# A change to a kernel

A Trainium2 kernel in raw Bass. Each change is traced through the code before it is run; then its result is given, and at the end why.

## The inputs

From the reference program:

~~~python
kernel_name = 'mk_adaln_ffn_d2_seqx_r8_c5d1bc'
~~~

The reference program's inputs, by name, type and shape:

~~~text
x: float32 [64, 32, 512]
cond_128: float32 [64, 128]
fside_S_0: float32 [32]
L0_cond_W0: float32 [128, 128]
L0_cond_b0: float32 [128]
L0_cond_W1: float32 [128, 128]
L0_cond_b1: float32 [128]
L0_cond_W2: float32 [128, 8]
L0_cond_b2: float32 [8]
L0_cond_weight: float32 [8, 32, 32, 1]
L0_cond_bias_k: float32 [8, 32]
L0_ffn_gate_w: float32 [8, 512]
L0_ffn_base_w: float32 [512, 512]
L0_ffn_base_b: float32 [512]
L0_ffn_lora_A: float32 [8, 16, 512]
L0_ffn_lora_B: float32 [8, 512, 16]
L1_cond_weight: float32 [32, 8, 9]
L1_cond_c_weight: float32 [32, 128]
L1_ffn_router_w: float32 [4, 512]
L1_ffn_A: float32 [4, 16, 512]
L1_ffn_B: float32 [4, 512, 16]
~~~

## The kernel

This version passes the check below. Parts that the changes do not touch are left out, as marked.

~~~python
from contextlib import ExitStack
import concourse.bass as bass
from concourse import mybir
F32 = mybir.dt.float32
F32R = mybir.dt.float32r
ALU = mybir.AluOpType
ACT = mybir.ActivationFunctionType
AX_X = mybir.AxisListType.X
P = 128
G = 4
TG = 4
C = 32
BT = P // C
D = 512
DC = D // P
NB = 64
TT = G * TG
TOK = TG * P
K0 = 8
E0 = 8
E1 = 4
R = 16
ER0 = E0 * R
ER1 = E1 * R
LG = ER0 + E0
PJ = ER1 + E1
QE, QO = 5, 4
NE, NO = QE * PJ, QO * PJ
TAPS = QE + QO
KB = 64 + K0
SCALE0 = 32.0 / 16.0
SCALE1 = 16.0 / 16.0 ** 0.5
A_COND, A_W0, A_W1, A_W2, A_B0, A_B1, A_B2, A_MB, A_N = 0, 64, 192, 320, 328, 329, 330, 338, 466
S_CTX, S_FS, S_BB, S_N = 0, 128, 129, 133
def two_layer_mixer(nc: bass.Bass, xT, early, wrep, lgw, wT, lbT, az, tapw, b1T, side, out):
    with ExitStack() as ctx:
        def sb(name, shape, dt=F32):
            return ctx.enter_context(nc.sbuf_tensor(name, shape, dt))
        def sem(name):
            return ctx.enter_context(nc.semaphore(name))
        ident = sb("ident", [P, P])
        ones = sb("ones", [P, P])
        ones_r = sb("ones_r", [P, P], F32R)
# ... lines 44 to 59 left out
        ZF_CHUNKS = -(-2 * TAPS * PJ // TOK)
# ... lines 61 to 75 left out
        tile_of = sb("tile_of", [NB, TT])
        place = sb("place", [NB, BT])
        place_r = sb("place_r", [NB, BT, C])
        attT = sb("attT", [K0, NB])
        mixT = sb("mixT", [P, TT, BT, C])
        mixbias = sb("mixbias", [P, TT])
        ctxbias = sb("ctxbias", [P, TT])
        lg_sum = sb("lg_sum", [P, LG])
        pj_sum = sb("pj_sum", [P, PJ])
        row_w = sb("row_w", [P, D], F32R)
        row_b = sb("row_b", [96, TOK], F32R)
        base_h = sb("base_h", [P, DC, D], F32R)
        base_l = sb("base_l", [P, DC, D], F32R)
        lb_h = sb("lb_h", [P, D], F32R)
        lb_l = sb("lb_l", [P, D], F32R)
        sw_h = sb("sw_h", [P, 2, NE], F32R)
        sw_l = sb("sw_l", [P, 2, NE], F32R)
        uw_h = sb("uw_h", [P, 2, NE], F32R)
        uw_l = sb("uw_l", [P, 2, NE], F32R)
        vw_h = sb("vw_h", [P, 2, NO], F32R)
# ... lines 96 to 100 left out
        xT_s = sb("xT_s", [P, 2, DC, TOK])
        xTh = sb("xTh", [P, DC, TOK], F32R)
        xTl = sb("xTl", [P, DC, TOK], F32R)
        p0 = sb("p0", [P, TG, D])
# ... lines 105 to 111 left out
        xs_flat = xs[:, :, :, :].rearrange("p a h n -> p (a h n)")
# ... lines 113 to 121 left out
        def x1_parts(i):
            return (x1Th, x1Tl) if i < G - 1 else (xTh, xTl)
        def sum_parts(i):
            return (xsh, xsl) if i < G - 1 else (base_h[:, 0:2, :], base_l[:, 0:2, :])
# ... lines 126 to 129 left out
        def gate_tiles(n, e):
            return dict(top=sb(f"top{n}", [P, TG]),
                        above=above[:, 0:TG * e * 2 * e].rearrange("p (t e s f) -> p t e s f", t=TG, s=2, f=e),
                        eq=eq[:, 0:TG * e * e].rearrange("p (t e f) -> p t e f", t=TG, f=e), rank=sb(f"rank{n}", [P, TG, e]),
                        dif=sb(f"dif{n}", [P, TG, e]), ex=sb(f"ex{n}", [P, TG, e]),
                        kept=sb(f"kept{n}", [P, TG, e]), tot=sb(f"tot{n}", [P, TG]),
                        inv=sb(f"inv{n}", [P, TG]), w=sb(f"w{n}", [P, TG, e]))
        gate0 = gate_tiles(0, E0)
        gate1 = gate_tiles(1, E1)
        ps = ctx.enter_context(nc.psum_tensor("ps", [P, 8, 512], F32))
        Y = (0, 1, 0, 1)
        DLT = (0, 1, 2, 3)
        XLG = (0, 1)
        LGM = (6, 0)
        P0 = (2, 3, 4, 5)
        LWT, PJB, MWT = 6, 7, 7
        RING = (2, 3, 4, 5)
        HID, ATT, LGS, BSUM = 7, 6, 5, 1
        attT_b = ps[0:K0, 6, 0:NB]
        mixb_b = ps[:, 6, 0:NB]
        ctx_b = ps[:, 6, NB:2 * NB]
        attb_b = ps[:, 7, 0:TT * K0]
        psum_b = ps[:, 7, 0:PJ]
        def ring(t, k):
            return RING[(3 * t + "SUV".index(k)) % len(RING)]
        def cols(t):
            return slice(t * P, (t + 1) * P)
        def lg_cols(t):
            return slice(t % 2 * LG, (t % 2 + 1) * LG)
        consts, const_step, place_step, place_ok, warm_ok, zero_ok = (
            sem(n) for n in ("consts", "const_step", "place_step", "place_ok", "warm_ok", "zero_ok"))
        in_early, in_wrep, in_lgw, in_side, in_lb, in_az, in_tap, in_b1 = (
            sem(f"in_{n}") for n in ("early", "wrep", "lgw", "side", "lb", "az", "tap", "b1"))
        in_base = [sem(f"in_base{c}") for c in range(DC)]
        xT_in = [[sem(f"xT_in{a}{c}") for c in range(DC)] for a in range(2)]
        out_done = [sem(f"out_done{c}") for c in range(DC)]
        h1_mm, h1_ok, h2_mm, h2_ok, att_mm, att_max, att_exp, att_inv, att_ok = (
            sem(n) for n in ("h1_mm", "h1_ok", "h2_mm", "h2_ok", "att_mm", "att_max", "att_exp", "att_inv", "att_ok"))
        attb_mm, attT_mm, attT_ok, prod_ok, agg_ok, mix_ok, mixb_mm, mixb_ok, obc_ok, obc_hi, obc_lo = (
            sem(n) for n in ("attb_mm", "attT_mm", "attT_ok", "prod_ok", "agg_ok", "mix_ok",
                             "mixb_mm", "mixb_ok", "obc_ok", "obc_hi", "obc_lo"))
        base_hi, base_lo, lb_hi, lb_lo, dif_ok, suv_hi, suv_lo, tap_hi, tap_lo, b1_hi, b1_lo = (
            sem(n) for n in ("base_hi", "base_lo", "lb_hi", "lb_lo", "dif_ok", "suv_hi", "suv_lo",
                             "tap_hi", "tap_lo", "b1_hi", "b1_lo"))
        lgsum_mm, lgsum_ok, bsum_mm, bsum_hi, bsum_lo, ctx_mm, ctx_ok, pjsum_mm, pjsum_ok, pj_ctx_ok = (
            sem(n) for n in ("lgsum_mm", "lgsum_ok", "bsum_mm", "bsum_hi", "bsum_lo", "ctx_mm", "ctx_ok",
                             "pjsum_mm", "pjsum_ok", "pj_ctx_ok"))
        x_hi, x_lo, xl_mm, xl_ok, p0_mm, p0_ok, lg_mm, lg_ok = (
            sem(n) for n in ("x_hi", "x_lo", "xl_mm", "xl_ok", "p0_mm", "p0_ok", "lg_mm", "lg_ok"))
        gate0_step, dif0_ok, ex0_ok, lw_ok, lwT_mm, lwT_hi, lwT_lo = (
            sem(n) for n in ("gate0_step", "dif0_ok", "ex0_ok", "lw_ok", "lwT_mm", "lwT_hi", "lwT_lo"))
        y_mm, x1_ok, x1_hi, x1_lo, xs_ok, xs_hi, xs_lo = (
            sem(n) for n in ("y_mm", "x1_ok", "x1_hi", "x1_lo", "xs_ok", "xs_hi", "xs_lo"))
        s_mm, u_mm, v_mm, s_ok, ze_ok, zo_ok, ze_hi, zo_hi, ze_lo, zo_lo, z_last = (
            sem(n) for n in ("s_mm", "u_mm", "v_mm", "s_ok", "ze_ok", "zo_ok", "ze_hi", "zo_hi", "ze_lo", "zo_lo", "z_last"))
# ... lines 185 to 187 left out
        MIX_STEPS = (1, 2, 4, 6)
        attb = attb_b.rearrange("p (t k) -> p t k", k=K0)
        def mw_half(where, half, a):
            rows = slice(half * ER1, (half + 1) * ER1)
            if where is ps:
                return ps[rows, MWT, 0:TG // 2 * P].rearrange("p (q n) -> p q n", n=P)
            return mwT[rows, :].rearrange("p (q a n) -> p q a n", a=2, n=P)[:, :, a, :]
        def x1_part(i, n):
            hi, lo = x1_parts(i)
            if i < G - 1:
                return x1T[:, i % 2, :, cols(n)], hi[:, :, cols(n)], lo[:, :, cols(n)]
            return x1T[:, i % 2, n, :], hi[:, n, :], lo[:, n, :]
        def sum_part(i, n):
            hi, lo = sum_parts(i)
            if i < G - 1:
                pair = x1T[:, i % 2, :, cols(n)].rearrange("p (h s) n -> p h s n", s=2)
                return pair[:, :, 0, :], pair[:, :, 1, :], xs[:, n % 2, :, :], hi[:, :, cols(n)], lo[:, :, cols(n)]
            return x1T[:, i % 2, 2 * n, :], x1T[:, i % 2, 2 * n + 1, :], xs_last[:, n, :], hi[:, n, :], lo[:, n, :]
        block = ctx.enter_context(nc.Block())
        @block.sync
        def _(sp):
            def load_xT(g, c):
                sp.dma_start(xT_s[:, g % 2, c, :], xT[g, :, c, :]).then_inc(xT_in[g % 2][c], 16)
# ... lines 211 to 223 left out
            for g in range(G):
                if g + 2 < G:
                    for c in range(DC):
                        sp.wait_ge(x1_ok, DC * g + c + 1)
                        load_xT(g + 2, c)
                if g:
# ... lines 230 to 238 left out
        def _(pool):
            nc.gpsimd.memset(warm[:, :], 0.0).then_inc(warm_ok, 1)
            nc.gpsimd.memset(ident[:, :], 0.0).then_inc(const_step, 1)
            nc.gpsimd.memset(ones_r[:, :].bitcast(F32), 1.0).then_inc(consts, 1)
            pool.wait_ge(const_step, 1)
            nc.gpsimd.affine_select(out=ident[:, :], in_=ident[:, :], compare_op=ALU.not_equal, fill=1.0,
                                    base=0, pattern=[[-1, P]], channel_multiplier=1).then_inc(consts, 1)
            nc.gpsimd.memset(ones[:, :], 1.0).then_inc(consts, 1)
            nc.gpsimd.memset(lower[:, :, :], 1.0).then_inc(const_step, 1)
            pool.wait_ge(const_step, 2)
            nc.gpsimd.affine_select(out=lower[:, :, :], in_=lower[:, :, :], compare_op=ALU.is_gt, fill=0.0,
                                    base=0, pattern=[[1, E0], [-1, E0]], channel_multiplier=0).then_inc(consts, 1)
            nc.gpsimd.memset(mixT[:, :, :, :].rearrange("p t j o -> p (t j o)"), 0.0).then_inc(zero_ok, 1)
            nc.gpsimd.memset(row_b[:, :].bitcast(F32), 0.0).then_inc(zero_ok, 1)
            def bias_rows(g):
                if g == 1:
                    pool.wait_ge(obc_hi, 2)
                    pool.wait_ge(obc_lo, 1)
                elif g:
                    pool.wait_ge(xs_lo, TG * g)
                b0 = g * TG * BT
                nc.gpsimd.tensor_tensor(obc, attT[:, b0:b0 + TG * BT].unsqueeze(2).to_broadcast([K0, TG * BT, C]),
                                        early_s[0:K0, A_MB:A_MB + C].unsqueeze(1).to_broadcast([K0, TG * BT, C]),
                                        ALU.mult).then_inc(obc_ok, 1)
            def context(g):
                nc.gpsimd.tensor_tensor(pj_ctx[:, :, :], pj_sum[:, :].unsqueeze(1).to_broadcast([P, TG, PJ]),
                                        ctxbias[:, TG * g:TG * (g + 1)].unsqueeze(2).to_broadcast([P, TG, PJ]),
                                        ALU.mult).then_inc(pj_ctx_ok, 1)
            def x_low(g, c):
                pool.wait_ge(x_hi, DC * g + c + 1)
                nc.gpsimd.tensor_tensor(xTl[:, c, :], xT_s[:, g % 2, c, :], xTh[:, c, :].bitcast(F32),
                                        ALU.subtract).then_inc(x_lo, 1)
            def z_low(p, t):
                pool.wait_ge(ze_hi, TG * p + t + 1)
                nc.gpsimd.tensor_tensor(zl[:, t, 0:QE, :].rearrange("p k e -> p (k e)"), zf[:, t % 2, 0:NE],
                                        zh[:, t, 0:QE, :].bitcast(F32).rearrange("p k e -> p (k e)"),
                                        ALU.subtract).then_inc(ze_lo, 1)
                pool.wait_ge(zo_hi, TG * p + t + 1)
                nc.gpsimd.tensor_tensor(zl[:, t, QE:TAPS, :].rearrange("p k e -> p (k e)"), zf[:, t % 2, NE:NE + NO],
                                        zh[:, t, QE:TAPS, :].bitcast(F32).rearrange("p k e -> p (k e)"),
                                        ALU.subtract).then_inc(zo_lo, 1)
            def x1_low(i, n):
                pool.wait_ge(x1_hi, TG * i + n + 1)
                full, hi, lo = x1_part(i, n)
                nc.gpsimd.tensor_tensor(lo, full, hi.bitcast(F32), ALU.subtract).then_inc(x1_lo, 1)
            def shifted_low(n, lo, full, hi):
                pool.wait_ge(suv_hi, n)
                nc.gpsimd.tensor_tensor(lo, full, hi.bitcast(F32), ALU.subtract).then_inc(suv_lo, 1)
            pool.wait_ge(in_early, 16)
            pool.wait_ge(attT_ok, 1)
            bias_rows(0)
            pool.wait_ge(in_az, 16)
            nc.gpsimd.tensor_tensor(ue[:, :, :], az_s[:, 0, :, :], az_s[:, 1, :, :], ALU.subtract).then_inc(dif_ok, 1)
            pool.wait_ge(base_lo, DC)
            pool.wait_ge(base_hi, DC)
            nc.gpsimd.tensor_tensor(ud, az_s[:, 0, :, PJ:NE], az_s[:, 1, :, 0:NO], ALU.subtract).then_inc(dif_ok, 1)
            shifted_low(1, sw_l[:, :, :], az_s[:, 1, :, :], sw_h[:, :, :])
            pool.wait_ge(lb_lo, 1)
            pool.wait_ge(dif_ok, 1)
            shifted_low(2, uw_l[:, :, :], ue[:, :, :], uw_h[:, :, :])
            pool.wait_ge(dif_ok, 2)
            shifted_low(3, vw_l[:, :, :], ud, vw_h[:, :, :])
            bias_rows(1)
            for c in range(DC):
                x_low(1, c)
            pool.wait_ge(tap_hi, 1)
            nc.gpsimd.tensor_tensor(tap_l[:, :, :].rearrange("p k c -> p (k c)"), tapw_s,
                                    tap_h[:, :, :].bitcast(F32).rearrange("p k c -> p (k c)"),
                                    ALU.subtract).then_inc(tap_lo, 1)
            pool.wait_ge(b1_hi, 1)
            nc.gpsimd.tensor_tensor(b1_l[:, :], b1T_s, b1_h[:, :].bitcast(F32), ALU.subtract).then_inc(b1_lo, 1)
            pool.wait_ge(lw_ok, 2)
            for t in range(TG):
                x1_low(0, t)
            pool.wait_ge(ctx_ok, 1)
            pool.wait_ge(pjsum_ok, 1)
            pool.wait_ge(mix_ok, BT * G)
            context(0)
            for i in range(1, G):
                p, n = i - 1, i + 1
                if n < G:
                    for c in range(DC):
                        x_low(n, c)
                    for t in range(TG):
                        z_low(p, t)
                        x1_low(i, t)
                    bias_rows(n)
                else:
                    for c in range(DC):
                        x1_low(i, c)
                    for t in range(TG):
                        z_low(p, t)
                pool.wait_ge(pj_ok, i)
                context(i)
            for t in range(TG - 1):
                z_low(G - 1, t)
        @block.scalar
        def _(act):
# ... lines 337 to 339 left out
            def x_high(g, c):
                act.wait_ge(xT_in[g % 2][c], 16 * (g // 2 + 1))
                if g and c == 0:
                    act.wait_ge(p0_mm, TG * g)
                nc.scalar.activation(xTh[:, c, :], xT_s[:, g % 2, c, :], ACT.Copy).then_inc(x_hi, 1)
            def xl_out(g, half):
                act.wait_ge(xl_mm, 2 * g + half + 1)
                if g and half == 0:
                    act.wait_ge(lw_ok, g)
                nc.scalar.activation(lgs[:, 2 * half:2 * half + 2, :].rearrange("p t e -> p (t e)"),
                                     ps[:, XLG[half], 0:2 * LG], ACT.Copy).then_inc(xl_ok, 1)
            def p0_out(g, t):
                act.wait_ge(p0_mm, TG * g + t + 1)
                if g == 0 and t == 0:
                    act.wait_ge(agg_ok, 1)
                nc.scalar.activation(p0[:, t, :], ps[:, P0[t], :], ACT.Copy).then_inc(p0_ok, 1)
            def s_out(p, t):
                act.wait_ge(s_mm, TG * p + t + 1)
                if TG * p + t >= 2:
                    act.wait_ge(zo_ok, TG * p + t - 1)
                nc.scalar.activation(s_sb[:, t % 2, :], ps[:, ring(t, "S"), 0:NE], ACT.Copy).then_inc(s_ok, 1)
            def z_high(p, t):
                act.wait_ge(ze_ok, TG * p + t + 1)
                if p and t == 0:
                    act.wait_ge(pj_mm, p)
                nc.scalar.activation(zh[:, t, 0:QE, :].rearrange("p k e -> p (k e)"), zf[:, t % 2, 0:NE],
                                     ACT.Copy).then_inc(ze_hi, 1)
                act.wait_ge(zo_ok, TG * p + t + 1)
                nc.scalar.activation(zh[:, t, QE:TAPS, :].rearrange("p k e -> p (k e)"), zf[:, t % 2, NE:NE + NO],
                                     ACT.Copy).then_inc(zo_hi, 1)
            def gate_exp(i, g, dif_ok, ex_ok):
                act.wait_ge(dif_ok, i + 1)
                nc.scalar.activation(g["ex"][:, :, :], g["dif"][:, :, :], ACT.Exp).then_inc(ex_ok, 1)
            def lwT_high(i):
                act.wait_ge(lwT_mm, i + 1)
                nc.scalar.activation(lwTh[:, :], ps[:, LWT, :], ACT.Copy).then_inc(lwT_hi, 1)
            def x1_high(i, n):
                if i < G - 1:
                    act.wait_ge(x1_ok, DC * (i + 1))
                    if i:
                        act.wait_ge(v_mm, TG * (i - 1) + n + 1)
                else:
                    act.wait_ge(x1_ok, DC * i + n + 1)
                    act.wait_ge(p0_mm, TG * G)
                full, hi, lo = x1_part(i, n)
                nc.scalar.activation(hi, full, ACT.Copy).then_inc(x1_hi, 1)
            def sums_high(i, n):
                act.wait_ge(xs_ok, TG * i + n + 1)
                even, odd, full, hi, lo = sum_part(i, n)
                nc.scalar.activation(hi, full, ACT.Copy).then_inc(xs_hi, 1)
            def mwT_high(p):
                act.wait_ge(mwT_mm, p + 1)
                for a in range(2):
                    nc.scalar.activation(mw_half(mwT, 0, a), mw_half(ps, a, a), ACT.Copy).then_inc(mwT_hi, 1)
            def bias_high(g):
                act.wait_ge(obc_ok, g + 1)
                if g:
                    act.wait_ge(y_mm, DC * g)
                for r in (0, 64):
                    nc.scalar.activation(row_b[r:r + K0, :], xs_flat[0:K0, :], ACT.Copy).then_inc(obc_hi, 1)
            def mix_place(g):
                act.wait_ge(agg_ok, MIX_STEPS[g])
                for j in range(BT):
                    rows = slice(j * C, (j + 1) * C)
                    nc.scalar.activation(mixT[rows, TG * g:TG * (g + 1), j, :], agg[rows, TG * g:TG * (g + 1), :],
                                         ACT.Copy).then_inc(mix_ok, 1)
            def base_high(c):
                act.wait_ge(in_base[c], 16)
                nc.scalar.activation(base_h[:, c, :], wT_s[:, c, :], ACT.Copy).then_inc(base_hi, 1)
            act.wait_ge(in_early, 16)
            act.wait_ge(h1_mm, 1)
# ... lines 411 to 420 left out
            act.wait_ge(attT_mm, 1)
            nc.scalar.activation(attT[:, :], attT_b, ACT.Copy).then_inc(attT_ok, 1)
            x_high(0, 2)
            x_high(0, 3)
            base_high(0)
            act.wait_ge(lgsum_mm, 1)
            nc.scalar.activation(lg_sum[:, :], ps[:, LGS, 0:LG], ACT.Copy).then_inc(lgsum_ok, 1)
            base_high(1)
            xl_out(0, 0)
# ... lines 430 to 434 left out
            act.wait_ge(in_az, 16)
            nc.scalar.activation(sw_h[:, :, :], az_s[:, 1, :, :], ACT.Copy).then_inc(suv_hi, 1)
            act.wait_ge(zero_ok, 2)
            bias_high(0)
            act.wait_ge(dif_ok, 1)
            nc.scalar.activation(uw_h[:, :, :], ue[:, :, :], ACT.Copy).then_inc(suv_hi, 1)
            act.wait_ge(in_lb, 16)
            nc.scalar.activation(lb_h[:, :], lbT_s, ACT.Copy).then_inc(lb_hi, 1)
            act.wait_ge(dif_ok, 2)
            nc.scalar.activation(vw_h[:, :, :], ud, ACT.Copy).then_inc(suv_hi, 1)
            gate_exp(0, gate0, dif0_ok, ex0_ok)
            act.wait_ge(bsum_mm, 1)
            nc.scalar.activation(row_w[:, :], ps[:, BSUM, :], ACT.Copy).then_inc(bsum_hi, 1)
            act.wait_ge(in_tap, 16)
            nc.scalar.activation(tap_h[:, :, :].rearrange("p k c -> p (k c)"), tapw_s, ACT.Copy).then_inc(tap_hi, 1)
            act.wait_ge(in_b1, 16)
            nc.scalar.activation(b1_h[:, :], b1T_s, ACT.Copy).then_inc(b1_hi, 1)
            for t in range(TG):
                p0_out(0, t)
            lwT_high(0)
            for c in range(DC):
                x_high(1, c)
            xl_out(1, 0)
            xl_out(1, 1)
            for g in range(1, G):
                mix_place(g)
            bias_high(1)
            act.wait_ge(pjsum_mm, 1)
            nc.scalar.activation(pj_sum[:, :], psum_b, ACT.Copy).then_inc(pjsum_ok, 1)
            for t in range(TG):
                x1_high(0, t)
            gate_exp(1, gate0, dif0_ok, ex0_ok)
            p0_out(1, 0)
            p0_out(1, 1)
            sums_high(0, 0)
            sums_high(0, 1)
            p0_out(1, 2)
            lwT_high(1)
            p0_out(1, 3)
            sums_high(0, 2)
            sums_high(0, 3)
            for i in range(1, G - 1):
                p, n = i - 1, i + 1
                for c in range(DC):
                    x_high(n, c)
                for t in range(TG):
                    s_out(p, t)
                    z_high(p, t)
                    x1_high(i, t)
                sums_high(i, 0)
# ... lines 485 to 524 left out
        def _(dve):
            GATE_STEPS = 7
            def gates(i, g, logits, e, scale, step_sem, dif_ok, ex_ok):
                count = [GATE_STEPS * i]
                def step(ins):
                    count[0] += 1
                    ins.then_inc(step_sem, 1)
                    dve.wait_ge(step_sem, count[0])
# ... lines 533 to 553 left out
            def minus(lo, full, hi):
                return nc.vector.tensor_tensor(lo, full, hi.bitcast(F32), ALU.subtract)
            def mix_sum(step, prod, t0, n):
                nc.vector.tensor_tensor(prod, attb[:, t0:t0 + n, :].unsqueeze(2).to_broadcast([P, n, C, K0]),
                                        wrep_s[:, :, :].unsqueeze(1).to_broadcast([P, n, C, K0]),
                                        ALU.mult).then_inc(prod_ok, 1)
                dve.wait_ge(prod_ok, step)
                nc.vector.reduce_sum(agg[:, t0:t0 + n, :], prod, AX_X).then_inc(agg_ok, 1)
            def mix_half(g, half):
                step = MIX_STEPS[g - 1] + half + 1
                dve.wait_ge(agg_ok, step - 1)
                mix_sum(step, prod_half, TG * g + half * TG // 2, TG // 2)
            def logits(i, t):
                dve.wait_ge(lg_mm, TG * i + 2 * (t // 2) + 2)
                if i == 0:
                    dve.wait_ge(lgsum_ok, 1)
                    dve.wait_ge(mixb_ok, 1)
                nc.vector.scalar_tensor_tensor(out=lgs[:, t, :], in0=lg_sum[:, :], scalar=mixbias[:, TG * i + t:TG * i + t + 1],
                                               in1=ps[:, LGM[t // 2], lg_cols(t)], op0=ALU.mult, op1=ALU.add).then_inc(lg_ok, 1)
            def route0(i):
                dve.wait_ge(lg_ok, TG * (i + 1))
                gates(i, gate0, lgs[:, :, ER0:LG], E0, SCALE0, gate0_step, dif0_ok, ex0_ok)
                if i:
                    dve.wait_ge(lwT_mm, i)
                nc.vector.tensor_tensor(lw[:, :, :].rearrange("p t (e r) -> p t e r", r=R),
                                        lgs[:, :, 0:ER0].rearrange("p t (e r) -> p t e r", r=R),
                                        gate0["w"][:, :, :].unsqueeze(3).to_broadcast([P, TG, E0, R]),
                                        ALU.mult).then_inc(lw_ok, 1)
            def lwT_low(i):
                dve.wait_ge(lwT_hi, i + 1)
                minus(lwTl[:, :], ps[:, LWT, :], lwTh[:, :]).then_inc(lwT_lo, 1)
            def bias_low(g):
                dve.wait_ge(obc_hi, 2 * (g + 1))
                minus(row_b[32:32 + K0, :], xs_flat[0:K0, :], row_b[0:K0, :]).then_inc(obc_lo, 1)
            def make_x1(i, c):
                dve.wait_ge(y_mm, DC * i + c + 1)
                dve.wait_ge(xT_in[i % 2][c], 16 * (i // 2 + 1))
                nc.vector.scalar_tensor_tensor(out=x1T[:, i % 2, c, :], in0=ps[:, Y[c], :],
                                               scalar=side_s[:, S_BB + c:S_BB + c + 1], in1=xT_s[:, i % 2, c, :],
                                               op0=ALU.add, op1=ALU.add).then_inc(x1_ok, 1)
            def z_full(p, t):
                dve.wait_ge(s_ok, TG * p + t + 1)
                dve.wait_ge(u_mm, TG * p + t + 1)
                if TG * p + t >= 2:
                    dve.wait_ge(ze_lo, TG * p + t - 1)
                    dve.wait_ge(zo_lo, TG * p + t - 1)
# ... lines 600 to 602 left out
                nc.vector.tensor_tensor(zf[:, t % 2, 0:NE], ps[:, ring(t, "U"), 0:NE], s_sb[:, t % 2, :],
                                        ALU.add).then_inc(ze_ok, 1)
                dve.wait_ge(v_mm, TG * p + t + 1)
                nc.vector.tensor_tensor(zf[:, t % 2, NE:NE + NO], ps[:, ring(t, "V"), 0:NO], s_sb[:, t % 2, 0:NO],
                                        ALU.add).then_inc(zo_ok, 1)
            def route1(p):
                dve.wait_ge(pj_mm, p + 1)
                dve.wait_ge(pj_ctx_ok, p + 1)
                nc.vector.tensor_tensor(pj[:, :, :], ps[:, PJB, 0:TG * PJ].rearrange("p (t e) -> p t e", e=PJ),
                                        pj_ctx[:, :, :], ALU.add).then_inc(pj_ok, 1)
                dve.wait_ge(pj_ok, p + 1)
                gates(p, gate1, pj[:, :, ER1:PJ], E1, SCALE1, gate1_step, dif1_ok, ex1_ok)
# ... lines 615 to 620 left out
            def mwT_low(p):
                for a in range(2):
                    dve.wait_ge(mwT_hi, 2 * p + a + 1)
                    minus(mw_half(mwT, 1, a), mw_half(ps, a, a), mw_half(mwT, 0, a)).then_inc(mwT_lo, 1)
            def make_out(p, c):
                dve.wait_ge(d_mm, DC * p + c + 1)
                if p:
                    dve.wait_ge(out_done[c], 16 * p)
                nc.vector.tensor_tensor(outb[:, c, :], ps[:, DLT[c], :], x1T[:, p % 2, c, :], ALU.add).then_inc(out_ok, 1)
            def sums(i, n):
                if i < G - 1:
                    dve.wait_ge(x1_ok, DC * (i + 1))
                    if n >= 2:
                        dve.wait_ge(xs_lo, TG * i + n - 1)
                    if n == 0:
                        dve.wait_ge(obc_lo, max(i, 1) + 1)
                else:
                    dve.wait_ge(x1_ok, DC * i + 2 * n + 2)
                even, odd, full, hi, lo = sum_part(i, n)
                nc.vector.tensor_tensor(full, even, odd, ALU.add).then_inc(xs_ok, 1)
            def sums_low(i, n):
                dve.wait_ge(xs_hi, TG * i + n + 1)
                even, odd, full, hi, lo = sum_part(i, n)
                minus(lo, full, hi).then_inc(xs_lo, 1)
            def x_low(c):
                dve.wait_ge(x_hi, c + 1)
                minus(xTl[:, c, :], xT_s[:, 0, c, :], xTh[:, c, :]).then_inc(x_lo, 1)
            def base_low(c):
                dve.wait_ge(base_hi, c + 1)
                minus(base_l[:, c, :], wT_s[:, c, :], base_h[:, c, :]).then_inc(base_lo, 1)
# ... lines 651 to 674 left out
            dve.wait_ge(mixb_mm, 1)
            dve.wait_ge(ctx_mm, 1)
            for j in range(BT):
                rows = slice(j * C, (j + 1) * C)
                last = nc.vector.tensor_copy(mixbias[rows, :], mixb_b[rows, j:NB:BT])
            last.then_inc(mixb_ok, 1)
            dve.wait_ge(in_side, 16)
            for j in range(BT):
                rows = slice(j * C, (j + 1) * C)
                last = nc.vector.tensor_scalar(ctxbias[rows, :], ctx_b[rows, j:NB:BT],
                                               side_s[rows, S_FS:S_FS + 1], None, ALU.add)
            last.then_inc(ctx_ok, 1)
            for t in range(TG):
                logits(0, t)
            dve.wait_ge(consts, 4)
            route0(0)
            bias_low(0)
            dve.wait_ge(lb_hi, 1)
            minus(lb_l[:, :], lbT_s, lb_h[:, :]).then_inc(lb_lo, 1)
            dve.wait_ge(bsum_hi, 1)
            minus(row_w[64:96, :], ps[64:96, BSUM, :], row_w[64:96, :]).then_inc(bsum_lo, 1)
            lwT_low(0)
            dve.wait_ge(base_lo, DC)
            mix_sum(2, prods[1], TG, TG)
            mix_half(2, 0)
            mix_half(2, 1)
            dve.wait_ge(suv_lo, 3)
            make_x1(0, 0)
            mix_half(3, 0)
            make_x1(0, 1)
            mix_half(3, 1)
            make_x1(0, 2)
            make_x1(0, 3)
            dve.wait_ge(agg_ok, MIX_STEPS[G - 1])
            bias_low(1)
            for t in range(TG):
                logits(1, t)
            route0(1)
            sums(0, 0)
            sums(0, 1)
            sums_low(0, 0)
            sums(0, 2)
            sums_low(0, 1)
            sums(0, 3)
            lwT_low(1)
            sums_low(0, 2)
            sums_low(0, 3)
            for i in range(1, G - 1):
                p, n = i - 1, i + 1
                for c in range(DC):
                    make_x1(i, c)
                if i == 1:
                    dve.wait_ge(tap_lo, 1)
                    dve.wait_ge(b1_lo, 1)
# ... lines 729 to 785 left out
        def _(pe):
            def keep_busy(bank, n):
                for _ in range(n):
                    nc.tensor.matmul(ps[:, bank, 0:2 * P], ones_r[:, :], ones_r[:, :].unsqueeze(1).to_broadcast([P, 2, P]),
                                     start=True, stop=True)
            def hi_lo(dst, stationary, moving, start=True, stop=True):
                n = len(stationary)
                for c in range(n):
                    (sh, sl), (mh, ml) = stationary[c], moving[c]
                    nc.tensor.matmul(dst, sh, mh, start=start and c == 0, stop=False)
                    nc.tensor.matmul(dst, sh, ml, start=False, stop=False)
                    last = nc.tensor.matmul(dst, sl, mh, start=False, stop=stop and c == n - 1)
                return last
            def mixer(i, t):
                return mixT[:, TG * i + t, :, :].rearrange("p j o -> p (j o)")
            def x_logits(g, half, tiles=(0, 1)):
                if g == 0:
                    pe.wait_ge(in_lgw, 16)
                elif g == 1:
                    if half == 0:
                        pe.wait_ge(lg_ok, TG)
                    else:
                        pe.wait_ge(xl_ok, 2)
                else:
                    pe.wait_ge(x1_ok, DC * (g - 1) + 3 + half)
                for t in (2 * half + a for a in tiles):
                    for c in range(DC):
                        pe.wait_ge(xT_in[g % 2][c], 16 * (g // 2 + 1))
                        last = nc.tensor.matmul(ps[:, XLG[half], lg_cols(t)], xT_s[:, g % 2, c, cols(t)], lgw_s[:, c, :],
                                                start=c == 0, stop=c == DC - 1)
                if tiles[-1]:
                    last.then_inc(xl_mm, 1)
            def mix_logits(i, t):
                pe.wait_ge(xl_ok, 2 * i + t // 2 + 1)
                if i < 2:
                    pe.wait_ge(mix_ok, BT * (i + 1))
                else:
                    pe.wait_ge(mix_ok, BT * G)
                if i and t == 0:
                    pe.wait_ge(lwT_lo, i)
                elif i == 1 and t == 2:
                    pe.wait_ge(x1_ok, DC - 1)
                nc.tensor.matmul(ps[:, LGM[t // 2], lg_cols(t)], mixer(i, t), lgs[:, t, :],
                                 start=True, stop=True).then_inc(lg_mm, 1)
            def x_base(g, t, chunks=range(DC)):
                for c in chunks:
                    pe.wait_ge(x_lo, DC * g + c + 1)
                    if g == 0:
                        pe.wait_ge(base_lo, c + 1)
                    if g == 1 and c == 0:
                        pe.wait_ge(p0_ok, t + 1)
                    elif g > 1 and c == 0:
                        if t == 0:
                            pe.wait_ge(ze_ok, TG * (g - 1))
                            pe.wait_ge(zo_ok, TG * (g - 1))
                    last = hi_lo(ps[:, P0[t], :], [(xTh[:, c, cols(t)], xTl[:, c, cols(t)])],
                                 [(base_h[:, c, :], base_l[:, c, :])], start=c == 0, stop=c == DC - 1)
                if chunks[-1] == DC - 1:
                    last.then_inc(p0_mm, 1)
            def turn_lw(i):
                pe.wait_ge(lw_ok, i + 1)
                for t in range(TG):
                    last = nc.tensor.transpose(ps[:, LWT, cols(t)], lw[:, t, :], ident[:, :])
                last.then_inc(lwT_mm, 1)
            def mix_base(i, c):
                if c >= 2:
                    pe.wait_ge(x1_ok, DC * i + c - 1)
                elif i < 2:
                    pe.wait_ge(lg_ok, TG * (i + 1))
                    pe.wait_ge(x1_ok if i else xl_ok, 4)
                else:
                    pe.wait_ge(out_ok, DC * (i - 2) + c + 1)
                if c == 0:
                    pe.wait_ge(obc_hi, 2 * (i + 1))
                    pe.wait_ge(obc_lo, i + 1)
                nc.tensor.matmul(ps[:, Y[c], :], row_w[0:KB, cols(c)], row_b[0:KB, :], start=True, stop=False)
                for t in range(TG):
                    pe.wait_ge(p0_ok, TG * i + t + 1)
                    nc.tensor.matmul(ps[:, Y[c], cols(t)], p0[:, t, cols(c)], mixer(i, t), start=False, stop=False)
            def experts0(i, c):
                if c == 0:
                    pe.wait_ge(lwT_lo, i + 1)
                    if i == 0:
                        pe.wait_ge(lb_lo, 1)
                hi_lo(ps[:, Y[c], :], [(lb_h[:, cols(c)], lb_l[:, cols(c)])], [(lwTh[:, :], lwTl[:, :])],
                      start=False).then_inc(y_mm, 1)
            def make_y(i):
                for c in range(DC):
                    mix_base(i, c)
                    experts0(i, c)
            def project(p, t):
                if p < G - 1:
                    pe.wait_ge(x1_lo, TG * p + t + 1)
                    pe.wait_ge(xs_lo, TG * p + t + 1)
                else:
                    pe.wait_ge(x1_lo, TG * p + DC)
                    pe.wait_ge(xs_lo, TG * p + 2)
                (sum_h, sum_l), (x1_h, x1_l) = sum_parts(p), x1_parts(p)
                if p == 0 and t == 0:
                    pe.wait_ge(suv_lo, 3)
                if t == 0 and p == G - 1:
                    pe.wait_ge(zo_ok, TG * p - 1)
                elif t == 2:
                    pe.wait_ge(zo_ok, TG * p + 1)
                elif t == 3:
                    pe.wait_ge(zo_ok, TG * p + 2)
                hi_lo(ps[:, ring(t, "S"), 0:NE], [(sum_h[:, h, cols(t)], sum_l[:, h, cols(t)]) for h in range(2)],
                      [(sw_h[:, h, :], sw_l[:, h, :]) for h in range(2)]).then_inc(s_mm, 1)
                if t == 0 and p == G - 1:
                    pe.wait_ge(s_ok, TG * p)
                elif t:
                    pe.wait_ge(s_ok, TG * p + t)
                hi_lo(ps[:, ring(t, "U"), 0:NE], [(x1_h[:, 2 * h, cols(t)], x1_l[:, 2 * h, cols(t)]) for h in range(2)],
                      [(uw_h[:, h, :], uw_l[:, h, :]) for h in range(2)]).then_inc(u_mm, 1)
                if t == 0 and p == G - 1:
                    pe.wait_ge(ze_ok, TG * p)
                elif t:
                    pe.wait_ge(ze_ok, TG * p + t)
                hi_lo(ps[:, ring(t, "V"), 0:NO],
                      [(x1_h[:, 2 * h + 1, cols(t)], x1_l[:, 2 * h + 1, cols(t)]) for h in range(2)],
                      [(vw_h[:, h, :], vw_l[:, h, :]) for h in range(2)]).then_inc(v_mm, 1)
            def taps(p):
                if p == 0:
                    pe.wait_ge(pjsum_ok, 1)
                else:
                    pe.wait_ge(mwT_lo, 2 * p)
                for ready, odd, ks in ((ze_lo, False, range(QE)), (zo_lo, True, range(QE, TAPS))):
                    if p == G - 1:
                        pe.wait_ge(ready, TG * G - 1)
                        pe.wait_ge(z_last, 2 if odd else 1)
                    else:
                        pe.wait_ge(ready, TG * (p + 1))
                    last = hi_lo(ps[:, PJB, 0:TG * PJ], [(tap_h[:, k, :], tap_l[:, k, :]) for k in ks],
                                 [(zh[:, :, k, :], zl[:, :, k, :]) for k in ks], start=not odd, stop=odd)
                last.then_inc(pj_mm, 1)
            def turn_mw(p):
                pe.wait_ge(mw_ok, p + 1)
                for q in range(TG // 2):
                    last = nc.tensor.transpose(ps[:, MWT, q * P:(q + 1) * P],
                                               mw[:, 2 * q:2 * q + 2, :].rearrange("p a e -> p (a e)"), ident[:, :])
                last.then_inc(mwT_mm, 1)
            def experts1(p, c):
                if c == 0:
# ... lines 929 to 970 left out
            nc.tensor.matmul(attb_b, place_r[:, :, :].rearrange("b j c -> b (j c)"),
                             att_d[:, :, :].rearrange("b t k -> b (t k)"), start=True, stop=True).then_inc(attb_mm, 1)
            x_logits(0, 0, (1,))
            x_logits(0, 1)
            pe.wait_ge(attT_ok, 1)
            nc.tensor.matmul(mixb_b, early_s[0:K0, A_MB:A_MB + P], attT[:, :], start=True, stop=True).then_inc(mixb_mm, 1)
            pe.wait_ge(in_side, 16)
            nc.tensor.matmul(ctx_b, side_s[:, S_CTX:S_CTX + P], early_s[:, A_COND:A_COND + NB],
                             start=True, stop=True).then_inc(ctx_mm, 1)
            pe.wait_ge(lgsum_ok, 1)
            for t in range(TG):
                x_base(0, t, (0,))
            for t in range(TG):
                x_base(0, t, (1,))
            pe.wait_ge(mixb_ok, 1)
            pe.wait_ge(ctx_ok, 1)
            for t in range(TG):
                mix_logits(0, t)
            pe.wait_ge(base_lo, DC)
            for n, part in enumerate((base_h, base_l)):
                for c in range(DC):
                    last = nc.tensor.matmul(ps[:, BSUM, :], ones_r[:, :], part[:, c, :],
                                            start=n + c == 0, stop=n == 1 and c == DC - 1)
            last.then_inc(bsum_mm, 1)
            for c in range(2, DC):
                for t in range(TG):
                    x_base(0, t, (c,))
            turn_lw(0)
            x_logits(1, 0)
            pe.wait_ge(bsum_lo, 1)
            x_logits(1, 1)
            make_y(0)
            pe.wait_ge(in_az, 16)
            pe.wait_ge(prod_ok, MIX_STEPS[G - 1])
            for m in range(2):
                for h in range(2):
                    last = nc.tensor.matmul(psum_b, ones[:, :], az_s[:, m, h, 2 * PJ:3 * PJ],
                                            start=m + h == 0, stop=m + h == 2)
            last.then_inc(pjsum_mm, 1)
            for t in range(TG):
                mix_logits(1, t)
            x_base(1, 0)
            x_base(1, 1)
            x_base(1, 2)
            x_base(1, 3, (0, 1))
            turn_lw(1)
            x_base(1, 3, (2, 3))
            for i in range(1, G - 1):
                p, n = i - 1, i + 1
                make_y(i)
# ... lines 1021 to 1057 left out
def kernel(**inputs):
# ... lines 1059 to 1063 left out
    def by_chunk(m):
        return m.reshape(*m.shape[:-1], 2, P, 2).swapaxes(-1, -2)
    def rows_by_chunk(m):
        return by_chunk(m.T).reshape(-1, DC, P).transpose(2, 1, 0)
# ... lines 1068 to 1076 left out
    early[0:K0, A_MB:A_MB + P] = _np.tile(a["L0_cond_bias_k"], (1, BT))
    side = _np.zeros((P, S_N), _np.float32)
    side[:, S_CTX:S_CTX + P] = _np.tile(a["L1_cond_c_weight"].T, (1, BT))
    side[:, S_FS] = _np.tile(a["fside_S_0"], BT)
    side[:, S_BB:S_BB + DC] = by_chunk(a["L0_ffn_base_b"]).reshape(DC, P).T
    wrep = _np.tile(a["L0_cond_weight"][..., 0].transpose(2, 1, 0), (BT, 1, 1))
# ... lines 1083 to 1098 left out
    CI = conv.shape[1]
# ... lines 1100 to 1107 left out
    for name, v in (("xT", xT), ("early", early), ("wrep", wrep), ("lgw", lgw), ("wT", wT), ("lbT", lbT),
# ... lines 1109 to 1111 left out
        args.append(nc.dram_tensor(f"in_{name}_dram", v.shape, _mybir.dt.from_np(v.dtype), kind="ExternalInput").ap())
    args.append(nc.dram_tensor("out_0_dram", (G, P, DC, TOK), F32, kind="ExternalOutput").ap())
# ... lines 1114 to 1118 left out
~~~

## The check

Each version is built for the chip and then run in the instruction-level simulator with its race detector on. The run must end, and the outputs must be finite and agree with the reference within bounds. A version can fail by a data race, a semaphore race, a deadlock, NaN or inf, wrong values, a read of memory that it has not written, or a refusal by the build. The simulator fills memory that was never written with NaN and refuses most reads of bytes that still belong to an earlier tile.

## Change 1, to the kernel above

~~~diff
--- before.py
+++ after.py
@@ -27,7 +27,7 @@
 QE, QO = 5, 4
 NE, NO = QE * PJ, QO * PJ
 TAPS = QE + QO
-KB = 64 + K0
+KB = 32 + K0
 SCALE0 = 32.0 / 16.0
 SCALE1 = 16.0 / 16.0 ** 0.5
 A_COND, A_W0, A_W1, A_W2, A_B0, A_B1, A_B2, A_MB, A_N = 0, 64, 192, 320, 328, 329, 330, 338, 466
@@ -82,8 +82,9 @@
         ctxbias = sb("ctxbias", [P, TT])
         lg_sum = sb("lg_sum", [P, LG])
         pj_sum = sb("pj_sum", [P, PJ])
-        row_w = sb("row_w", [P, D], F32R)
-        row_b = sb("row_b", [96, TOK], F32R)
+        row_w = sb("row_w", [1, D])
+        sum_w = sb("sum_w", [P, DC])
+        row_b = sb("row_b", [KB, TOK], F32R)
         base_h = sb("base_h", [P, DC, D], F32R)
         base_l = sb("base_l", [P, DC, D], F32R)
         lb_h = sb("lb_h", [P, D], F32R)
@@ -144,7 +145,7 @@
         P0 = (2, 3, 4, 5)
         LWT, PJB, MWT = 6, 7, 7
         RING = (2, 3, 4, 5)
-        HID, ATT, LGS, BSUM = 7, 6, 5, 1
+        HID, ATT, LGS, BSUM, WSUM, BROW = 7, 6, 5, 1, 1, 6
         attT_b = ps[0:K0, 6, 0:NB]
         mixb_b = ps[:, 6, 0:NB]
         ctx_b = ps[:, 6, NB:2 * NB]
@@ -171,8 +172,8 @@
         base_hi, base_lo, lb_hi, lb_lo, dif_ok, suv_hi, suv_lo, tap_hi, tap_lo, b1_hi, b1_lo = (
             sem(n) for n in ("base_hi", "base_lo", "lb_hi", "lb_lo", "dif_ok", "suv_hi", "suv_lo",
                              "tap_hi", "tap_lo", "b1_hi", "b1_lo"))
-        lgsum_mm, lgsum_ok, bsum_mm, bsum_hi, bsum_lo, ctx_mm, ctx_ok, pjsum_mm, pjsum_ok, pj_ctx_ok = (
-            sem(n) for n in ("lgsum_mm", "lgsum_ok", "bsum_mm", "bsum_hi", "bsum_lo", "ctx_mm", "ctx_ok",
+        lgsum_mm, lgsum_ok, bsum_mm, bsum_ok, wsum_mm, wsum_ok, brow_mm, xb_ok, ctx_mm, ctx_ok, pjsum_mm, pjsum_ok, pj_ctx_ok = (
+            sem(n) for n in ("lgsum_mm", "lgsum_ok", "bsum_mm", "bsum_ok", "wsum_mm", "wsum_ok", "brow_mm", "xb_ok", "ctx_mm", "ctx_ok",
                              "pjsum_mm", "pjsum_ok", "pj_ctx_ok"))
         x_hi, x_lo, xl_mm, xl_ok, p0_mm, p0_ok, lg_mm, lg_ok = (
             sem(n) for n in ("x_hi", "x_lo", "xl_mm", "xl_ok", "p0_mm", "p0_ok", "lg_mm", "lg_ok"))
@@ -252,7 +253,6 @@
             nc.gpsimd.memset(row_b[:, :].bitcast(F32), 0.0).then_inc(zero_ok, 1)
             def bias_rows(g):
                 if g == 1:
-                    pool.wait_ge(obc_hi, 2)
                     pool.wait_ge(obc_lo, 1)
                 elif g:
                     pool.wait_ge(xs_lo, TG * g)
@@ -394,9 +394,8 @@
             def bias_high(g):
                 act.wait_ge(obc_ok, g + 1)
                 if g:
-                    act.wait_ge(y_mm, DC * g)
-                for r in (0, 64):
-                    nc.scalar.activation(row_b[r:r + K0, :], xs_flat[0:K0, :], ACT.Copy).then_inc(obc_hi, 1)
+                    act.wait_ge(brow_mm, g)
+                nc.scalar.activation(row_b[0:K0, :], xs_flat[0:K0, :], ACT.Copy).then_inc(obc_hi, 1)
             def mix_place(g):
                 act.wait_ge(agg_ok, MIX_STEPS[g])
                 for j in range(BT):
@@ -444,7 +443,7 @@
             nc.scalar.activation(vw_h[:, :, :], ud, ACT.Copy).then_inc(suv_hi, 1)
             gate_exp(0, gate0, dif0_ok, ex0_ok)
             act.wait_ge(bsum_mm, 1)
-            nc.scalar.activation(row_w[:, :], ps[:, BSUM, :], ACT.Copy).then_inc(bsum_hi, 1)
+            nc.scalar.activation(row_w[:, :], ps[0:1, BSUM, :], ACT.Copy).then_inc(bsum_ok, 1)
             act.wait_ge(in_tap, 16)
             nc.scalar.activation(tap_h[:, :, :].rearrange("p k c -> p (k c)"), tapw_s, ACT.Copy).then_inc(tap_hi, 1)
             act.wait_ge(in_b1, 16)
@@ -466,13 +465,11 @@
             gate_exp(1, gate0, dif0_ok, ex0_ok)
             p0_out(1, 0)
             p0_out(1, 1)
-            sums_high(0, 0)
-            sums_high(0, 1)
             p0_out(1, 2)
             lwT_high(1)
             p0_out(1, 3)
-            sums_high(0, 2)
-            sums_high(0, 3)
+            for t in range(TG):
+                sums_high(0, t)
             for i in range(1, G - 1):
                 p, n = i - 1, i + 1
                 for c in range(DC):
@@ -583,11 +580,21 @@
                 dve.wait_ge(lwT_hi, i + 1)
                 minus(lwTl[:, :], ps[:, LWT, :], lwTh[:, :]).then_inc(lwT_lo, 1)
             def bias_low(g):
-                dve.wait_ge(obc_hi, 2 * (g + 1))
+                dve.wait_ge(obc_hi, g + 1)
                 minus(row_b[32:32 + K0, :], xs_flat[0:K0, :], row_b[0:K0, :]).then_inc(obc_lo, 1)
+            def bias_x(i, c):
+                dve.wait_ge(brow_mm, i + 1)
+                dve.wait_ge(xT_in[i % 2][c], 16 * (i // 2 + 1))
+                dve.wait_ge(x_lo, DC * i + c + 1)
+                dve.wait_ge(xl_mm, 2 * (i + 1))
+                if i == 0:
+                    dve.wait_ge(wsum_ok, 1)
+                nc.vector.scalar_tensor_tensor(out=xT_s[:, i % 2, c, :], in0=ps[:, BROW, :], scalar=sum_w[:, c:c + 1],
+                                               in1=xT_s[:, i % 2, c, :], op0=ALU.mult, op1=ALU.add).then_inc(xb_ok, 1)
             def make_x1(i, c):
+                bias_x(i, c)
                 dve.wait_ge(y_mm, DC * i + c + 1)
-                dve.wait_ge(xT_in[i % 2][c], 16 * (i // 2 + 1))
+                dve.wait_ge(xb_ok, DC * i + c + 1)
                 nc.vector.scalar_tensor_tensor(out=x1T[:, i % 2, c, :], in0=ps[:, Y[c], :],
                                                scalar=side_s[:, S_BB + c:S_BB + c + 1], in1=xT_s[:, i % 2, c, :],
                                                op0=ALU.add, op1=ALU.add).then_inc(x1_ok, 1)
@@ -691,32 +698,29 @@
             bias_low(0)
             dve.wait_ge(lb_hi, 1)
             minus(lb_l[:, :], lbT_s, lb_h[:, :]).then_inc(lb_lo, 1)
-            dve.wait_ge(bsum_hi, 1)
-            minus(row_w[64:96, :], ps[64:96, BSUM, :], row_w[64:96, :]).then_inc(bsum_lo, 1)
+            dve.wait_ge(wsum_mm, 1)
+            nc.vector.tensor_copy(sum_w[:, :], ps[:, WSUM, 0:DC]).then_inc(wsum_ok, 1)
             lwT_low(0)
             dve.wait_ge(base_lo, DC)
             mix_sum(2, prods[1], TG, TG)
-            mix_half(2, 0)
-            mix_half(2, 1)
             dve.wait_ge(suv_lo, 3)
-            make_x1(0, 0)
-            mix_half(3, 0)
-            make_x1(0, 1)
-            mix_half(3, 1)
-            make_x1(0, 2)
-            make_x1(0, 3)
-            dve.wait_ge(agg_ok, MIX_STEPS[G - 1])
+            for c in range(DC):
+                make_x1(0, c)
             bias_low(1)
             for t in range(TG):
                 logits(1, t)
             route0(1)
+            for g in (2, 3):
+                for half in range(2):
+                    mix_half(g, half)
+            dve.wait_ge(agg_ok, MIX_STEPS[G - 1])
+            lwT_low(1)
             sums(0, 0)
             sums(0, 1)
             sums_low(0, 0)
             sums(0, 2)
             sums_low(0, 1)
             sums(0, 3)
-            lwT_low(1)
             sums_low(0, 2)
             sums_low(0, 3)
             for i in range(1, G - 1):
@@ -822,7 +826,7 @@
                 else:
                     pe.wait_ge(mix_ok, BT * G)
                 if i and t == 0:
-                    pe.wait_ge(lwT_lo, i)
+                    pe.wait_ge(xb_ok, DC * i)
                 elif i == 1 and t == 2:
                     pe.wait_ge(x1_ok, DC - 1)
                 nc.tensor.matmul(ps[:, LGM[t // 2], lg_cols(t)], mixer(i, t), lgs[:, t, :],
@@ -855,13 +859,13 @@
                     pe.wait_ge(x1_ok if i else xl_ok, 4)
                 else:
                     pe.wait_ge(out_ok, DC * (i - 2) + c + 1)
-                if c == 0:
-                    pe.wait_ge(obc_hi, 2 * (i + 1))
-                    pe.wait_ge(obc_lo, i + 1)
-                nc.tensor.matmul(ps[:, Y[c], :], row_w[0:KB, cols(c)], row_b[0:KB, :], start=True, stop=False)
                 for t in range(TG):
                     pe.wait_ge(p0_ok, TG * i + t + 1)
-                    nc.tensor.matmul(ps[:, Y[c], cols(t)], p0[:, t, cols(c)], mixer(i, t), start=False, stop=False)
+                    nc.tensor.matmul(ps[:, Y[c], cols(t)], p0[:, t, cols(c)], mixer(i, t), start=t == 0, stop=False)
+            def bias_row(i):
+                pe.wait_ge(lwT_lo, i + 1)
+                pe.wait_ge(obc_lo, i + 1)
+                nc.tensor.matmul(ps[:, BROW, :], ones_r[0:KB, :], row_b[:, :], start=True, stop=True).then_inc(brow_mm, 1)
             def experts0(i, c):
                 if c == 0:
                     pe.wait_ge(lwT_lo, i + 1)
@@ -872,6 +876,8 @@
             def make_y(i):
                 for c in range(DC):
                     mix_base(i, c)
+                    if c == 0:
+                        bias_row(i)
                     experts0(i, c)
             def project(p, t):
                 if p < G - 1:
@@ -995,9 +1001,13 @@
             for c in range(2, DC):
                 for t in range(TG):
                     x_base(0, t, (c,))
+            pe.wait_ge(bsum_ok, 1)
+            for c in range(DC):
+                last = nc.tensor.matmul(ps[:, WSUM, c:c + 1], row_w[0:1, cols(c)], ones[0:1, 0:1], start=True, stop=True)
+            last.then_inc(wsum_mm, 1)
             turn_lw(0)
             x_logits(1, 0)
-            pe.wait_ge(bsum_lo, 1)
+            pe.wait_ge(wsum_ok, 1)
             x_logits(1, 1)
             make_y(0)
             pe.wait_ge(in_az, 16)
~~~

### Trace

1. The hunks in order.
- `KB` goes from 72 to 40.
- `row_w` becomes [1, 512] in F32, `sum_w` [128, 4] is new, and `row_b` becomes [40, 512].
- `WSUM` = bank 1 and `BROW` = bank 6 are named.
- Semaphores `bsum_hi` and `bsum_lo` give way to `bsum_ok`, `wsum_mm`, `wsum_ok`, `brow_mm`, `xb_ok`.
- Pool `bias_rows(1)` loses its `obc_hi` wait.
- ACT `bias_high` makes one copy, and its reuse wait becomes `brow_mm`.
- ACT copies one row of bank 1 into `row_w`.
- ACT regroups `sums_high(0, t)`.
- DVE `bias_low` counts `obc_hi` by one per group; `bias_x` is new and called in `make_x1`.
- DVE makes `sum_w`, moves four `mix_half` calls below `route0(1)`, and moves `lwT_low(1)` up.
- PE `mix_logits` waits on `xb_ok`; `mix_base` drops the bias matmul; `bias_row` is new.
- PE adds four one-column matmuls into bank 1 and waits on `wsum_ok`.

2. Is the new algebra the same? Before, Y[c] received the column sum of W times the sum of `row_b` rows, with the F32R splits. Now `ones_r[0:KB, :]` against `row_b[:, :]` gives, on every partition, the sum over rows 0 to 7 (high) and 32 to 39 (low); rows 8 to 31 are zero by `nc.gpsimd.memset(row_b...)`. `sum_w[:, c]` holds row_w[128c + p], from a [1, 128] stationary and the [1, 1] `ones[0:1, 0:1]`. `bias_x` multiplies the two and adds x. The value is the same product.

3. Does `start=t == 0` in `mix_base` lose columns? The Trainium skill's PSUM page states that a first matmul clears the written bits of the whole 2 KiB bank in the quadrants it writes, without touching data, and that later matmuls overwrite where a bit is clear. t = 0 clears and writes columns 0 to 127; t = 1, 2, 3 overwrite 128 to 511; `experts0` then adds over all 512. For the `WSUM` columns, each start clears bits only, so columns already written keep their data. Both are sound.

4. Bank 1 around `WSUM`: ACT reads it and increments `bsum_ok`; PE waits `bsum_ok` 1 before the four matmuls; DVE waits `wsum_mm` 1 and copies; PE waits `wsum_ok` 1 before `x_logits(1, 1)` writes bank 1. `x_logits(1, 0)` in between writes bank 0, released by `lg_ok` 4. The bank is ordered throughout.

5. Bank 6 around `BROW`: `bias_row(0)` waits `lwT_lo` 1, and that increment follows ACT's read (`lwT_hi`) and DVE's own. `bias_x` waits `brow_mm` 1. The next writer, `mix_logits(1, 0)`, waits `xb_ok` 4, which only the fourth `bias_x(0, c)` reaches. So no second engine meets a read there.

6. `bias_x` overwrites `xT_s` in place. The readers are the logits matmuls (`xl_mm` 2(i+1)), `x_high` and `x_low` (`x_lo` 4i+c+1, which itself follows `x_hi`), and `make_x1`, which waits `xb_ok`. The reload waits `x1_ok`. For i = 0, `xl_mm` 2 comes from `x_logits(0, 1)`. Readers and writer are ordered.

7. `row_b` reuse: `bias_high(1)` waits `brow_mm` 1, after the matmul read all 40 rows; that matmul waited `obc_lo` 1, so DVE's read of rows 0 to 7 was also done. Pool's rewrite of `obc` waits `obc_lo` 1, and `bias_low(0)` had waited `obc_hi` 1, so both reads of the region are covered.

8. Does the early DVE `wsum_mm` wait block? PE needs `bsum_ok`, which ACT posts after `bsum_mm`; PE's intervening `x_base(0, ...)` needs `x_lo` 4 and `base_lo` 4. The old `lwT_low(0)` at this place needed `turn_lw(0)`, which follows those same matmuls, so the left-out DVE lines already supply them. The wait can be met.

9. Now the moved DVE block. Order on DVE: `mix_sum(2, prods[1], TG, TG)`, which brings `agg_ok` and `prod_ok` to 2; `make_x1(0, 0..3)`; `bias_low(1)`; `logits(1, t)`; `route0(1)`; only then `mix_half(2, ...)` and `mix_half(3, ...)`, which give steps 3, 4, 5, 6. Who needs 3 to 6 earlier?

10. First candidate, ACT. Its printed, untouched order is `for g in range(1, G): mix_place(g)` and then `bias_high(1)`. With `MIX_STEPS = (1, 2, 4, 6)`:
- `mix_place(1)` waits `agg_ok` 2, which is met.
- `mix_place(2)` waits `agg_ok` 4. The count is 2.

Meanwhile DVE reaches `bias_low(1)` and its `dve.wait_ge(obc_hi, g + 1)`, that is `obc_hi` 2. `bias_high(0)` gave 1; the second comes only from `bias_high(1)`, behind `mix_place(2)` and `mix_place(3)` on ACT. DVE therefore waits for ACT's increment, and ACT waits for `agg_ok` 4, which DVE issues after `bias_low(1)`. Could the left-out DVE lines have raised `agg_ok` further? `mix_half(2, 0)` is step 3, and `mix_sum` waits `prod_ok` equal to its step, so the earlier part contributes exactly one. The cycle stands.

11. Second candidate, PE. After `make_y(0)` comes `pe.wait_ge(prod_ok, MIX_STEPS[G - 1])`, a wait for 6, before `mix_logits(1, t)`. DVE's `logits(1, 0)` needs `lg_mm` 6 from those matmuls, and its `prod_ok` 3 to 6 come after `route0(1)`. This is a separate cycle, which would hold even without the first. In the old order, the four `mix_half` calls stood above `bias_low(1)` and fed both waits.

12. Does the run get that far? `make_y(0)` needs `xl_ok` 4; `xl_out(1, 0)` and `xl_out(1, 1)` stand before the `mix_place` loop, and `x_high(1, c)` needs only `p0_mm` 4. PE's `mix_base(0, 2)` needs `x1_ok` 1 from `make_x1(0, 0)`, and `suv_lo` 3 comes from Pool after `lb_lo`. So `make_x1(0, 3)` completes and DVE stops at `bias_low(1)`.

13. Operand checks: `bias_x` has one PSUM tensor, one SBUF tensor and a [128, 1] scalar; the row copy is one partition to one partition; `bias_low` reads both SBUF inputs from partition 0. Nothing for the build to refuse shows. Space shrinks or grows by bytes only.

14. Weighing: steps 3 to 8 leave no race or wrong value in the part executed before the stop. Steps 10 and 11 each give a cycle that no schedule escapes, since each engine's instruction order is fixed. The forecast is a deadlock, with DVE at `obc_hi` 2, ACT at `agg_ok` 4 and PE at `prod_ok` 6. Lines 929 to 970 and the other omitted parts do not bear on it.

Verdict before the run: it deadlocks (chance of passing: 2 in 100).

### Result

The version deadlocked.

~~~text
DeadlockException: Deadlock detected!
simulate(): machine quiescent with 40 timeline(s) still parked — deadlock:
  core 0 I-1650: parked on SemWait { wait: SyncWait { sync_type: semaphore, id: 142, ant_name: Some("prod_ok"), wait_mode: sem_ge_imm, wait_value: Some(6), wait_reg: None }, receive_overhead_ns: 29 }
  core 0 I-170: parked on SemWait { wait: SyncWait { sync_type: semaphore, id: 185, ant_name: Some("lw_ok"), wait_mode: sem_ge_imm, wait_value: Some(2), wait_reg: None }, receive_overhead_ns: 8 }
  core 0 I-384: parked on SemWait { wait: SyncWait { sync_type: semaphore, id: 143, ant_name: Some("agg_ok"), wait_mode: sem_ge_imm, wait_value: Some(4), wait_reg: None }, receive_overhead_ns: 8 }
[cut]
~~~

## Trying a fix

Steps 10 and 11 found this. I-1650 is PE's `prod_ok` 6, and I-143's neighbour in the list, I-170, is Pool's `lw_ok` 2, a consequence. ACT's `agg_ok` 4 has its name but a cut list hides DVE. Both cycles need the four `mix_half` calls above `bias_low(1)`.

~~~diff
--- before.py
+++ after.py
@@ -704,15 +704,16 @@
             dve.wait_ge(base_lo, DC)
             mix_sum(2, prods[1], TG, TG)
+            mix_half(2, 0)
+            mix_half(2, 1)
             dve.wait_ge(suv_lo, 3)
             for c in range(DC):
                 make_x1(0, c)
+                if c < 2:
+                    mix_half(3, c)
+            dve.wait_ge(agg_ok, MIX_STEPS[G - 1])
             bias_low(1)
             for t in range(TG):
                 logits(1, t)
             route0(1)
-            for g in (2, 3):
-                for half in range(2):
-                    mix_half(g, half)
-            dve.wait_ge(agg_ok, MIX_STEPS[G - 1])
             lwT_low(1)
             sums(0, 0)
~~~

The `mix_half` calls and the `agg_ok` 6 wait regain their old order among the `make_x1` calls, so `agg_ok` and `prod_ok` reach 6 before DVE waits for `obc_hi` 2 or `lg_mm` 6. The new bias path stays. What remains is risk in parts first run now: `bias_x` in later groups, whose waits `brow_mm`, `x_lo` and `xl_mm` lean on left-out DVE and PE order, and bank 6. The printed order supports them. Chance of passing: 77 in 100.

The patched version passed the check.

The run confirms that the patched version passes in the simulator; it was not run on a chip. The patch cures the fault and gives up the change's deferral of the four products below `route0(1)`. "Both cycles need the four `mix_half` calls above `bias_low(1)`" is too strong: with the calls left below `route0(1)`, `mix_place(2)` and `mix_place(3)` would have to follow `gate_exp(1, gate0, dif0_ok, ex0_ok)`, since `route0(1)` needs that result, and, with `psum_b` kept in bank 7, ACT's copy into `pj_sum`, PE's `prod_ok` wait and the bank 7 matmuls behind it would have to move later too. "I-143's neighbour" is also wrong: 143 is the semaphore id of `agg_ok`, and the instruction parked on it is I-384. The forecast's leaning on left-out order was a guess.

## Why change 1 failed

The deciding rule comes from the code: each engine issues its listed waits in order, and every increment needed lies behind another wait. A chip would hang too: the Trainium skill's page on debugging hangs lists unsatisfiable semaphore waits as a cause. In the kernel before the change the `mix_half` calls stood before `bias_low(1)`.

The trace in hindsight. Step 12's "only" is loose: `x_high(1, c)` also waits for its `xT_in` load, which does not change the outcome. Step 10 decided the case, and step 11 adds the second cycle. Step 10's starting count rests partly on a left-out first `mix_sum`, but follows from the step numbers passed to it. The message alone does not settle all of steps 3 to 8. The patched version leaves the new algebra and its semaphores in place and passed, so on the simulator they held.

To carry over. When calls that raise a counting semaphore are moved later on one in-order engine, list every wait for those counts on the other engines and check that nothing the mover must first wait for stands behind one of them.
